# A change to a kernel

A Trainium2 kernel in Tile for eight cores. Each change is traced through the code before it is run; then its result is given, and at the end why.

## The inputs

From the reference program:

~~~python
kernel_name = 'mk_adj_preln_d2_adj_512_aa432c'
def setup_float32(seed: int = 0):
    np.random.seed(seed)
    _w = jnp.asarray
    def _rec_inputs():
        import jax
        import jax.numpy as jnp
        _gk = jax.random.key(0)
        x = -0.0003929 + 0.9999 * jax.random.normal(jax.random.fold_in(_gk, 1), (32, 512, 512), jnp.float32)
        _w = (1.0 + jnp.arange(512, dtype=jnp.float32)) ** -0.5
        _w = _w / _w.mean()
        _pij = jnp.clip(0.03125 * _w[:, None] * _w[None, :], 0.0, 1.0)
        _a = jax.random.uniform(jax.random.fold_in(_gk, 2), (32, 512, 512)) < _pij
        _a = jnp.logical_or(_a, jnp.eye(512, dtype=bool))
        _af = _a.astype(jnp.float32)
        _af = _af * jax.random.uniform(jax.random.fold_in(_gk, 3), (32, 512, 512), jnp.float32, 0.05, 1)
        adj = _af
        _nm = jnp.ones((32, 512), dtype=bool)
        nodemask = jnp.where(_nm, 1.0, 0.0).astype(jnp.float32)
        return x, adj, nodemask
    x, adj, nodemask = _rec_inputs()
    def _L0_gnn_setup():
        import jax, jax.numpy as jnp
        import numpy as np
        EPS = 1e-06
        key = jax.random.key(0)
        k1, k2, k3 = jax.random.split(key, 3)
        B, N, F, O = (8, 4096, 512, 512)
        x = jax.random.normal(k1, (B, N, F), dtype=jnp.float32)
        adj = jax.random.uniform(k2, (B, N, N), dtype=jnp.float32)
        W = jax.random.normal(k3, (O, 2 * F), dtype=jnp.float32) * (1.0 / np.sqrt(2 * F))
        return {'x': x, 'adj': adj, 'W': W}
    _L0_gnn_all = _L0_gnn_setup()
    _L0_gnn_in = {k: v for k, v in _L0_gnn_all.items() if k in ('W', )}
    del _L0_gnn_all
    def _L1_gnn_setup():
        import jax, jax.numpy as jnp
        import numpy as np
        B, N, IN_DIM, ATT_DIM = (2, 8192, 512, 512)
        key = jax.random.key(0)
        k1, k2, k3, k4 = jax.random.split(key, 4)
        X = jax.random.normal(k1, (B, N, IN_DIM), dtype=jnp.float32)
        adj = jax.random.uniform(k2, (B, N, N), dtype=jnp.float32)
        mask = jnp.ones((B, N), dtype=jnp.float32)
        Wqk = jax.random.normal(k3, (IN_DIM, 2 * ATT_DIM), dtype=jnp.float32) / np.sqrt(IN_DIM)
        Wv = jax.random.normal(k4, (IN_DIM, IN_DIM), dtype=jnp.float32) / np.sqrt(IN_DIM)
        return {'X': X, 'adj': adj, 'mask': mask, 'Wqk': Wqk, 'Wv': Wv}
    _L1_gnn_all = _L1_gnn_setup()
    _L1_gnn_in = {k: v for k, v in _L1_gnn_all.items() if k in ('Wqk', 'Wv', )}
    del _L1_gnn_all
    return {
        "x": x,
        "adj": adj,
        "nodemask": nodemask,
        "L0_gnn_W": _L0_gnn_in["W"],
        "L1_gnn_Wqk": _L1_gnn_in["Wqk"],
        "L1_gnn_Wv": _L1_gnn_in["Wv"],
    }
def setup_inputs():
    return {k: jnp.asarray(v).astype(jnp.bfloat16) for k, v in setup_float32(0).items()}
~~~

## The kernel

This version passes the check below.

~~~python
from concourse import bass, mybir
from concourse.masks import make_identity
from concourse.libnrt import PhysicalAddress, get_dma_mask_from_physical
from concourse.replica_groups import logical_to_physical_core_id
BF = mybir.dt.bfloat16
F32 = mybir.dt.float32
ACTF = mybir.ActivationFunctionType
ALU = mybir.AluOpType
NB = 4
C = 4
P = 128
N = 512
KB = 1024
HELD = 256
ALL = ("core_a", "core_b", "hbm")
def input_shard_spec():
    return {
        "x": (ALL, None, None),
        "adj": (ALL, None, None),
        "nodemask": (ALL, None),
    }
def _sender_masks(arm):
    base = arm.logical - arm.logical % 8
    root = logical_to_physical_core_id(base)
    masks = [get_dma_mask_from_physical(logical_to_physical_core_id(base + r), root) for r in range(8)]
    return PhysicalAddress.from_phys(root), masks
def kernel(tc, ins, outs):
    from contextlib import ExitStack
    with ExitStack() as ctx:
        _kernel(ctx, tc, ins, outs[0])
def _kernel(ctx, tc, ins, out):
    nc = tc.nc
    x, adj, nodemask = ins["x"], ins["adj"], ins["nodemask"]
    w0, wqk, wv = ins["L0_gnn_W"], ins["L1_gnn_Wqk"], ins["L1_gnn_Wv"]
    inv_scale = float(N) ** -0.5
    const = ctx.enter_context(tc.sbuf_pool(name="const", bufs=1))
    keep = ctx.enter_context(tc.sbuf_pool(name="keep", bufs=1))
    big = ctx.enter_context(tc.sbuf_pool(name="big", bufs=1))
    sm = ctx.enter_context(tc.sbuf_pool(name="sm", bufs=2))
    psum = ctx.enter_context(tc.psum_pool(name="ps", bufs=7))
    psmall = ctx.enter_context(tc.psum_pool(name="pss", bufs=1))
    pid = nc.sync.partition_id()
    is0 = pid == 0
    is0a = nc.scalar.partition_id() == 0
    Z = 56 * KB
    def early(shape, name, kb):
        return big.tile(shape, BF, name=name, offset=Z + kb * KB)
    w0t = early([P, 2 * C, N], "w0t", 0)
    wqkt = early([P, 2 * C, N], "wqkt", 8)
    xs = [early([P, C, N], f"x{b}", 16 + 4 * b) for b in range(NB)]
    ats = [keep.tile([P, C, N], BF, name=f"at{b}") for b in range(NB)]
    x1s = [keep.tile([P, C, N], BF, name=f"x1_{b}") for b in range(NB)]
    h1s = [keep.tile([P, C, N], BF, name=f"h1_{b}") for b in range(NB)]
    h1ts = [keep.tile([P, C * C, P], BF, name=f"h1t{b}") for b in range(NB)]
    wvs = const.tile([P, C, N], BF, name="wvs")
    m = const.tile([P, C, N], BF, name="m")
    maskr = const.tile([NB * C, P], BF, name="maskr")
    maskc = const.tile([P, NB * C], F32, name="maskc")
    nmask = const.tile([P, NB * C], F32, name="nmask")
    epsc = const.tile([P, 1], F32, name="epsc")
    nc.vector.memset(epsc[:], 1e-5)
    def dma_t(out_ap, in_ap):
        return nc.sync.dma_start_transpose(out=out_ap, in_=in_ap)
    def rows_of(t, b):
        return t[b].rearrange("(c p) f -> p c f", p=P)
    def load_x(b):
        return nc.sync.dma_start(out=xs[b][:], in_=rows_of(x, b))
    def load_adj(b):
        return nc.sync.dma_start(out=h1s[b][:], in_=rows_of(adj, b))
    for c, queue in enumerate([nc.sync, nc.scalar, nc.sync, nc.scalar]):
        queue.dma_start(out=xs[0][:, c, :], in_=rows_of(x, 0)[:, c, :])
    nc.scalar.dma_start(out=maskr[:], in_=nodemask[:, :].rearrange("b (c p) -> (b c) p", p=P))
    nc.scalar.preload_act_table_set("natural_log_exp_and_others")
    for d in (C, C + 2):
        dma_t(w0t[:, d : d + 2, :], w0[:, d * P : (d + 2) * P])
    for d in (0, 2):
        for k in (0, C):
            dma_t(wqkt[:, k + d : k + d + 2, :], wqk[:, (k + d) * P : (k + d + 2) * P])
        if d == 0:
            load_x(1)
    dma_t(w0t[:, :C, :], w0[:, :N])
    load_adj(1)
    dma_t(ats[0][:], adj[0])
    load_x(2)
    identb = const.tile([P, P], BF, name="identb")
    make_identity(nc, identb[:])
    identf = const.tile([P, P], F32, name="identf")
    make_identity(nc, identf[:])
    ones = const.tile([P, 1], BF, name="ones")
    nc.vector.memset(ones[:], 1.0)
    warm = const.tile([P, N], BF, name="warm")
    nc.vector.memset(warm[:], 0.0)
    pw = psum.tile([P, N], F32, name="pw", tag="mm")
    for _ in range(8):
        nc.tensor.matmul(pw[:], warm[:, :P], warm[:], start=True, stop=True)
    def in_order(insts):
        for a, b in zip(insts, insts[1:]):
            tc.add_manual_dep(
                b.ins, a.ins.name,
                mybir.DependencyInfo(mybir.DependencyClass.NoSync, mybir.DependencyReason.DATA), reason="in_order",
            )
    def row_stats(src, mv, chunks, after=None):
        for c in chunks:
            st = sm.tile([P, 6], F32, name="st", bufs=4)
            bn = nc.vector.bn_stats(out=st[:], in_=src[:, c, :])
            if c == 0 and after is not None:
                in_order([after, bn])
            nc.vector.bn_aggr(out=mv[:, c, :], in_=st[:])
    def center_relu(src, mv, dst, c):
        return nc.vector.tensor_scalar(
            out=dst[:, c, :], in0=src[:, c, :], scalar1=mv[:, c, 0:1], scalar2=0.0, op0=ALU.subtract, op1=ALU.max
        )
    def inv_std(mv, rs):
        ln = nc.scalar.activation(rs, mv[:, :, 1], ACTF.Ln, bias=epsc[:])
        return ln, nc.scalar.activation(rs, rs, ACTF.Exp, scale=-0.5)
    hts, rdegs, rs0s, rs1s = {}, {}, {}, {}
    def inv_deg(b, deg):
        rdeg = rdegs[b] = sm.tile([P, C], F32, name="rdeg")
        nc.vector.tensor_scalar(out=deg[:], in0=deg[:], scalar1=1e-6, scalar2=None, op0=ALU.max)
        nc.vector.reciprocal(rdeg[:], deg[:])
    def first_g():
        h = early([P, C, N], "h0", 32)
        ht = hts[0] = early([P, C * C, P], "ht0", 40)
        g = gs[0] = early([P, C, N], "g0", 48)
        mv = sm.tile([P, C, 2], F32, name="mv")
        rs = rs0s[0] = const.tile([P, C], F32, name="rs0")
        stats, aggrs, relus, copies = [], [], [], []
        for k in range(C):
            st = sm.tile([P, 6], F32, name="st", bufs=4)
            stats.append(nc.vector.bn_stats(out=st[:], in_=xs[0][:, k, :]))
            aggrs.append(nc.vector.bn_aggr(out=mv[:, k, :], in_=st[:]))
            relus.append(center_relu(xs[0], mv, h, k))
            pt = psum.tile([P, N], BF, name="pt0", tag="mm")
            for f in range(C):
                nc.tensor.transpose(pt[:, f * P : (f + 1) * P], h[:, k, f * P : (f + 1) * P], identb[:])
            copies.append(
                nc.scalar.copy(ht[:, k * C : (k + 1) * C, :], pt[:].rearrange("p (a b) -> p a b", a=C))
            )
            if k:
                g_chunk_mm(ht, k - 1)
        g_chunk_mm(ht, C - 1)
        ln, _ = inv_std(mv[:], rs[:])
        in_order(copies + [ln])
        order = stats[:1]
        for k in range(C):
            order += [aggrs[k]] + stats[k + 1 : k + 2] + [relus[k]]
        in_order(order)
        outs0 = [g_chunk_out(g, i, rs) for i in range(C)]
        in_order(outs0)
        return outs0[-1]
    def prep0(b, act_after=None, dve_after=None):
        h = early([P, C, N], f"h{b}", 32 + 4 * (b % 2))
        ht = hts[b] = early([P, C * C, P], f"ht{b}", 40 + 4 * (b % 2))
        mv = sm.tile([P, C, 2], F32, name="mv")
        rs = sm.tile([P, C], F32, name="rs")
        deg = sm.tile([P, C], F32, name="deg")
        row_stats(xs[b], mv, range(C), dve_after)
        ln, _ = inv_std(mv[:], rs[:])
        if act_after is not None:
            in_order([act_after, ln])
        for c in range(C):
            a = h1s[b][:, c, :]
            if b == 1 and c < 2:
                nc.vector.reduce_sum(out=deg[:, c : c + 1], in_=a, axis=mybir.AxisListType.X)
            else:
                nc.scalar.activation(a, a, ACTF.Copy, accum_out=deg[:, c : c + 1])
        inv_deg(b, deg)
        nc.vector.tensor_mul(rs[:], rs[:], deg[:])
        if b == 1:
            for c in range(C):
                center_relu(xs[b], mv, h, c)
                last = nc.vector.tensor_scalar_mul(h[:, c, :], h[:, c, :], rs[:, c : c + 1])
        else:
            nb = sm.tile([P, C], F32, name="nb")
            nc.vector.scalar_tensor_tensor(
                out=nb[:], in0=mv[:, :, 0], scalar=-1.0, in1=rs[:], op0=ALU.mult, op1=ALU.mult
            )
            for c in range(C):
                last = nc.scalar.activation(
                    h[:, c, :], xs[b][:, c, :], ACTF.Relu, bias=nb[:, c : c + 1], scale=rs[:, c : c + 1]
                )
        return last, dma_t(ht[:], h[:].rearrange("p c f -> p (c f)"))
    gs = {}
    pgs = {}
    def g_chunk_mm(ht, i):
        pg = pgs[i] = psum.tile([P, N], F32, name="pg", tag="mm")
        for f in range(C):
            nc.tensor.matmul(pg[:], ht[:, i * C + f, :], w0t[:, C + f, :], start=f == 0, stop=f == C - 1)
    def g_chunk_out(g, i, scale):
        return nc.scalar.activation(g[:, i, :], pgs[i][:], ACTF.Copy, scale=scale[:, i : i + 1])
    def layer0_g(b):
        g = gs[b] = early([P, C, N], f"g{b}", 48 + 4 * (b % 2))
        for i in range(C):
            g_chunk_mm(hts[b], i)
            g_chunk_out(g, i, rdegs[b])
    def layer0_first():
        at, ht, g = ats[0], hts[0], gs[0]
        x1 = x1s[0]
        for i in range(C):
            po = psum.tile([P, N], F32, name="po", tag="mm")
            for f in range(C):
                nc.tensor.matmul(po[:], ht[:, i * C + f, :], w0t[:, f, :], start=f == 0, stop=f == C - 1)
            nc.scalar.activation(x1[:, i, :], po[:], ACTF.Copy, scale=rs0s[0][:, i : i + 1])
        pd = psmall.tile([P, C], F32, name="pd", tag="small")
        for i in range(C):
            for j in range(C):
                nc.tensor.matmul(
                    pd[:, i : i + 1], at[:, j, i * P : (i + 1) * P], ones[:], start=j == 0, stop=j == C - 1
                )
        deg = sm.tile([P, C], F32, name="deg")
        nc.vector.tensor_copy(deg[:], pd[:])
        inv_deg(0, deg)
        for i in range(C):
            pa = psum.tile([P, N], F32, name="pa", tag="mm")
            for j in range(C):
                nc.tensor.matmul(
                    pa[:], at[:, j, i * P : (i + 1) * P], g[:, j, :], start=j == 0, stop=j == C - 1
                )
            y = sm.tile([P, N], BF, name="y")
            nc.vector.scalar_tensor_tensor(
                out=y[:], in0=pa[:], scalar=rdegs[0][:, i : i + 1], in1=x1[:, i, :], op0=ALU.mult, op1=ALU.add
            )
            nc.vector.tensor_scalar(out=x1[:, i, :], in0=y[:], scalar1=0.0, scalar2=None, op0=ALU.max)
            nc.gpsimd.tensor_add(x1[:, i, :], x1[:, i, :], xs[0][:, i, :])
    def layer0(b):
        at, ht, g = ats[b], hts[b], gs[b]
        for i in range(C):
            po = psum.tile([P, N], F32, name="po", tag="mm")
            for f in range(C):
                nc.tensor.matmul(po[:], ht[:, i * C + f, :], w0t[:, f, :], start=f == 0, stop=False)
            for j in range(C):
                nc.tensor.matmul(po[:], at[:, j, i * P : (i + 1) * P], g[:, j, :], start=False, stop=j == C - 1)
            y = sm.tile([P, N], BF, name="y")
            nc.scalar.activation(y[:], po[:], ACTF.Relu, scale=rdegs[b][:, i : i + 1])
            nc.vector.tensor_add(x1s[b][:, i, :], y[:], xs[b][:, i, :])
    def prep1(b):
        h1 = h1s[b]
        mv = sm.tile([P, C, 2], F32, name="mv")
        rs = rs1s[b] = const.tile([P, C], F32, name=f"rs1_{b}")
        mr = sm.tile([P, C], F32, name="mr")
        row_stats(x1s[b], mv, range(C))
        for c in range(C):
            center_relu(x1s[b], mv, h1, c)
        inv_std(mv[:], rs[:])
        nc.vector.tensor_mul(mr[:], maskc[:, b * C : (b + 1) * C], rs[:])
        dma_t(h1ts[b][:], h1[:].rearrange("p c f -> p (c f)"))
        for c in range(C):
            nc.gpsimd.tensor_scalar_mul(h1[:, c, :], h1[:, c, :], mr[:, c : c + 1])
    def setup_m():
        pqs = [psum.tile([P, N], F32, name="pq", tag="mm") for f in range(C)]
        for d in range(C):
            for f in range(C):
                nc.tensor.matmul(
                    pqs[f][:], wqkt[:, d, f * P : (f + 1) * P], wqkt[:, C + d, :], start=d == 0, stop=d == C - 1
                )
        for f in range(C):
            nc.scalar.copy(m[:, f, :], pqs[f][:])
    def setup_mask():
        pm = psmall.tile([P, NB * C], BF, name="pm", tag="small")
        nc.tensor.transpose(pm[:], maskr[:], identb[0 : NB * C, 0 : NB * C])
        nc.vector.tensor_copy(maskc[:], pm[:])
        nc.vector.tensor_scalar_mul(nmask[:], maskc[:], -inv_scale)
    sems_used = [0]
    def send(cc, b, i, cols):
        o = os[b]
        groups = [(1, 8)] if b < NB - 2 else [(1, 4), (4, 8)]
        sems = cc.sems[sems_used[0] : sems_used[0] + len(groups)]
        sem_first = sems_used[0] == 0
        sems_used[0] += len(groups)
        for arm in tc.SwitchCoreId([mybir.EngineType.Pool], n=128):
            root, masks = _sender_masks(arm)
            r = arm.logical % 8
            if r:
                sem = next(s for s, (lo, hi) in zip(sems, groups) if lo <= r < hi)
                cc.remote_dma(
                    recv[b][:, r - 1, i, cols], o[:, i, cols], remote_sem=sem, pid=root.pnc, routing_id=root.rid,
                    dma_engine_mask=masks[r],
                )
            else:
                if sem_first:
                    cc.wait_entry_barrier(synchronizes=[])
                for sem, (lo, hi) in zip(sems, groups):
                    cc.wait_inc(
                        sem, sum(k.bit_count() for k in masks[lo:hi]), acquire=[recv[b][:, lo - 1 : hi - 1, i, cols]]
                    )
        rows = slice(i * P, (i + 1) * P)
        nc.scalar.dma_start(out=out[b, rows, cols], in_=o[:, i, cols], cond=is0a)
        for lo, hi in groups:
            nc.sync.dma_start(
                out=out[NB * lo + b : NB * hi : NB, rows, cols].rearrange("r p f -> p r f"),
                in_=recv[b][:, lo - 1 : hi - 1, i, cols],
                cond=is0,
            )
    os = {}
    def layer1(b, cc, held):
        x1, at, h1, h1t = x1s[b], ats[b], h1s[b], h1ts[b]
        nm = sm.tile([P, C], F32, name="nm")
        nc.vector.tensor_mul(nm[:], nmask[:, b * C : (b + 1) * C], rs1s[b][:])
        w = sm.tile([P, C], F32, name="w")
        pr = psmall.tile([1, N], F32, name="pr", tag="small")
        mn = sm.tile([1, 1], F32, name="mn")
        def to_row(i):
            return nc.tensor.transpose(pr[:, i * P : (i + 1) * P], w[:, i : i + 1], identf[:])
        for i in range(C):
            rows = slice(i * P, (i + 1) * P)
            pt = psum.tile([P, N], F32, name="pt1", tag="mm")
            for f in range(C):
                nc.tensor.matmul(pt[:], h1t[:, i * C + f, :], m[:, f, :], start=f == 0, stop=f == C - 1)
            ts = sm.tile([P, N], F32, name="ts", tag="y0")
            nc.scalar.copy(ts[:], pt[:])
            if i:
                to_row(i - 1)
            pa = psum.tile([P, N], F32, name="pa1", tag="mm")
            for j in range(C):
                nc.tensor.matmul(pa[:], at[:, j, rows], h1[:, j, :], start=j == 0, stop=j == C - 1)
            junk = sm.tile([P, N], BF, name="junk", bufs=1)
            nc.vector.scalar_tensor_tensor(
                out=junk[:], in0=ts[:], scalar=nm[:, i : i + 1], in1=pa[:], op0=ALU.mult, op1=ALU.mult,
                accum_out=w[:, i : i + 1],
            )
        nc.vector.tensor_reduce(out=mn[:, 0:1], in_=pr[:, : (C - 1) * P], axis=mybir.AxisListType.X, op=ALU.min)
        p = sm.tile([P, C], F32, name="p")
        o = os[b] = keep.tile([P, C, N], BF, name="o", bufs=2)
        chain = []
        class VPart:
            def __init__(self, i, cols=slice(0, N)):
                self.i, self.cols, self.width = i, cols, cols.stop - cols.start
            def matmuls(self, fs):
                if fs[0] == 0:
                    self.pv = psum.tile([P, N], F32, name="pv", tag="mm")
                i = self.i
                return [
                    nc.tensor.matmul(
                        self.pv[:, : self.width], h1t[:, i * C + f, :], wvs[:, f, self.cols],
                        start=f == 0, stop=f == C - 1,
                    )
                    for f in fs
                ]
            def scaled(self):
                self.v = sm.tile([P, N], BF, name="vs", bufs=3)
                return nc.scalar.activation(
                    self.v[:, : self.width], self.pv[:, : self.width], ACTF.Copy,
                    scale=rs1s[b][:, self.i : self.i + 1],
                )
            def finish(self, p):
                i, cols = self.i, self.cols
                inst = nc.vector.scalar_tensor_tensor(
                    out=o[:, i, cols], in0=self.v[:, : self.width], scalar=p[:, i : i + 1], in1=x1[:, i, cols],
                    op0=ALU.mult, op1=ALU.add,
                )
                send(cc, b, i, cols)
                return inst
        every = range(C)
        parts = [VPart(i) for i in range(C - 1)] + [VPart(C - 1, slice(0, HELD))]
        v0, v1 = parts[:2]
        if held:
            chain += held.matmuls(every)
            held.scaled()
            chain += v0.matmuls(every[:2])
            rest = every[2:]
        else:
            chain += v0.matmuls(every[:3])
            rest = every[3:]
        chain.append(to_row(C - 1))
        mx = sm.tile([1, 1], F32, name="mx")
        last = sm.tile([1, P], F32, name="last")
        minimum = nc.vector.tensor_scalar(
            out=last[:], in0=pr[:, (C - 1) * P :], scalar1=0.0, scalar2=mn[:, 0:1], op0=ALU.add, op1=ALU.min,
            accum_out=mx[:],
        )
        e = sm.tile([1, N], BF, name="e", bufs=1)
        z = sm.tile([1, 1], F32, name="z")
        exp = nc.scalar.activation(e[:], pr[:], ACTF.Exp, bias=mx[:], scale=-1.0, accum_out=z[:])
        zr = sm.tile([1, 1], BF, name="zr")
        with nc.allow_low_precision("a factor of bf16 results"):
            nc.vector.reciprocal(zr[:], z[:])
        if held:
            in_order([minimum, held.finish(held.p)])
        chain += v0.matmuls(rest) + v1.matmuls(every)
        in_order([exp, v0.scaled()])
        if not held:
            chain += parts[2].matmuls(every[:1])
        pp = psmall.tile([P, C], F32, name="pp", tag="small")
        for i in range(C):
            chain.append(
                nc.tensor.matmul(pp[:, i : i + 1], e[:, i * P : (i + 1) * P], zr[:], start=True, stop=True)
            )
        v0.finish(pp)
        nc.vector.tensor_copy(p[:], pp[:])
        v1.scaled()
        v1.finish(p)
        for part in parts[2:]:
            done = part is parts[2] and not held
            chain += part.matmuls(every[1:] if done else every)
            part.scaled()
            part.finish(p)
        in_order(chain)
        held = VPart(C - 1, slice(HELD, N))
        held.p = p
        return held
    g0_done = first_g()
    setup_m()
    h1_done, h1_sent = prep0(1, act_after=g0_done)
    after_prep1 = tc.cur_priority
    load_adj(2)
    chain = [h1_sent, dma_t(ats[1][:], adj[1]), load_x(3), load_adj(3), dma_t(ats[2][:], adj[2])]
    layer0_first()
    after_first = tc.cur_priority
    layer0_g(1)
    with tc.high_priority(offset=tc.cur_priority - after_prep1):
        _, h2_sent = prep0(2, dve_after=h1_done)
    setup_mask()
    layer0(1)
    chain += [
        h2_sent,
        dma_t(ats[3][:], adj[3]),
        nc.sync.dma_start(out=wvs[:], in_=wv[:, :].rearrange("(c p) d -> p c d", p=P)),
    ]
    in_order(chain)
    layer0_g(2)
    prep1(0)
    with tc.high_priority(offset=tc.cur_priority - after_first):
        prep0(3)
    layer0(2)
    layer0_g(3)
    prep1(1)
    prep1(2)
    layer0(3)
    prep1(3)
    fence = const.tile([P, NB], BF, name="fence")
    for b in range(NB):
        nc.gpsimd.tensor_copy(fence[:, b : b + 1], h1ts[b][:, C * C - 1, P - 1 : P])
    recv = [big.tile([P, 7, C, N], BF, name=f"recv{b}", offset=28 * KB * b) for b in range(NB)]
    with tc.collective(
        replica_groups=[list(range(8))], shared_outs=[t[:] for t in recv], sems=6 * (C + 1)
    ) as cc:
        held = None
        for b in range(NB):
            held = layer1(b, cc, held)
        held.matmuls(range(C))
        held.scaled()
        held.finish(held.p)
~~~

## The check

Each version is built for the chip and then run in the instruction-level simulator with its race detector on. The run must end, and the outputs must be finite and agree with the reference within bounds. A version can fail by a data race, a semaphore race, a deadlock, NaN or inf, wrong values, a read of memory that it has not written, or a refusal by the build. The simulator fills memory that was never written with NaN and refuses most reads of bytes that still belong to an earlier tile. Tile gives a tile its slot at its first write; tiles of one tag take their slots in the order in which the code first writes them, while other ready work may be reordered; a deadlock over slots is found when the kernel is built.

## Change 1, to the kernel above

~~~diff
--- before.py
+++ after.py
@@ -99,10 +99,12 @@
                 b.ins, a.ins.name,
                 mybir.DependencyInfo(mybir.DependencyClass.NoSync, mybir.DependencyReason.DATA), reason="in_order",
             )
-    def row_stats(src, mv, chunks, after=None):
+    def row_stats(src, mv, chunks, after=None, name=None):
         for c in chunks:
             st = sm.tile([P, 6], F32, name="st", bufs=4)
             bn = nc.vector.bn_stats(out=st[:], in_=src[:, c, :])
+            if name:
+                note(name, bn)
             if c == 0 and after is not None:
                 in_order([after, bn])
             nc.vector.bn_aggr(out=mv[:, c, :], in_=st[:])
@@ -113,11 +115,15 @@
     def inv_std(mv, rs):
         ln = nc.scalar.activation(rs, mv[:, :, 1], ACTF.Ln, bias=epsc[:])
         return ln, nc.scalar.activation(rs, rs, ACTF.Exp, scale=-0.5)
+    steps = {}
+    def note(name, inst):
+        steps.setdefault(name, []).append(inst)
+        return inst
     hts, rdegs, rs0s, rs1s = {}, {}, {}, {}
     def inv_deg(b, deg):
         rdeg = rdegs[b] = sm.tile([P, C], F32, name="rdeg")
-        nc.vector.tensor_scalar(out=deg[:], in0=deg[:], scalar1=1e-6, scalar2=None, op0=ALU.max)
-        nc.vector.reciprocal(rdeg[:], deg[:])
+        note(f"inv{b}", nc.vector.tensor_scalar(out=deg[:], in0=deg[:], scalar1=1e-6, scalar2=None, op0=ALU.max))
+        note(f"inv{b}", nc.vector.reciprocal(rdeg[:], deg[:]))
     def first_g():
         h = early([P, C, N], "h0", 32)
         ht = hts[0] = early([P, C * C, P], "ht0", 40)
@@ -163,22 +169,24 @@
             if b == 1 and c < 2:
                 nc.vector.reduce_sum(out=deg[:, c : c + 1], in_=a, axis=mybir.AxisListType.X)
             else:
-                nc.scalar.activation(a, a, ACTF.Copy, accum_out=deg[:, c : c + 1])
+                note(f"deg{b}", nc.scalar.activation(a, a, ACTF.Copy, accum_out=deg[:, c : c + 1]))
         inv_deg(b, deg)
-        nc.vector.tensor_mul(rs[:], rs[:], deg[:])
+        note(f"inv{b}", nc.vector.tensor_mul(rs[:], rs[:], deg[:]))
         if b == 1:
             for c in range(C):
                 center_relu(xs[b], mv, h, c)
                 last = nc.vector.tensor_scalar_mul(h[:, c, :], h[:, c, :], rs[:, c : c + 1])
         else:
             nb = sm.tile([P, C], F32, name="nb")
-            nc.vector.scalar_tensor_tensor(
+            negated = nc.vector.scalar_tensor_tensor(
                 out=nb[:], in0=mv[:, :, 0], scalar=-1.0, in1=rs[:], op0=ALU.mult, op1=ALU.mult
             )
+            note(f"inv{b}", negated)
             for c in range(C):
                 last = nc.scalar.activation(
                     h[:, c, :], xs[b][:, c, :], ACTF.Relu, bias=nb[:, c : c + 1], scale=rs[:, c : c + 1]
                 )
+                note(f"h{b}", last)
         return last, dma_t(ht[:], h[:].rearrange("p c f -> p (c f)"))
     gs = {}
     pgs = {}
@@ -192,7 +200,7 @@
         g = gs[b] = early([P, C, N], f"g{b}", 48 + 4 * (b % 2))
         for i in range(C):
             g_chunk_mm(hts[b], i)
-            g_chunk_out(g, i, rdegs[b])
+            note(f"g{b}", g_chunk_out(g, i, rdegs[b]))
     def layer0_first():
         at, ht, g = ats[0], hts[0], gs[0]
         x1 = x1s[0]
@@ -200,7 +208,7 @@
             po = psum.tile([P, N], F32, name="po", tag="mm")
             for f in range(C):
                 nc.tensor.matmul(po[:], ht[:, i * C + f, :], w0t[:, f, :], start=f == 0, stop=f == C - 1)
-            nc.scalar.activation(x1[:, i, :], po[:], ACTF.Copy, scale=rs0s[0][:, i : i + 1])
+            note("y0", nc.scalar.activation(x1[:, i, :], po[:], ACTF.Copy, scale=rs0s[0][:, i : i + 1]))
         pd = psmall.tile([P, C], F32, name="pd", tag="small")
         for i in range(C):
             for j in range(C):
@@ -217,10 +225,11 @@
                     pa[:], at[:, j, i * P : (i + 1) * P], g[:, j, :], start=j == 0, stop=j == C - 1
                 )
             y = sm.tile([P, N], BF, name="y")
-            nc.vector.scalar_tensor_tensor(
+            total = nc.vector.scalar_tensor_tensor(
                 out=y[:], in0=pa[:], scalar=rdegs[0][:, i : i + 1], in1=x1[:, i, :], op0=ALU.mult, op1=ALU.add
             )
-            nc.vector.tensor_scalar(out=x1[:, i, :], in0=y[:], scalar1=0.0, scalar2=None, op0=ALU.max)
+            note("sum0", total)
+            note("sum0", nc.vector.tensor_scalar(out=x1[:, i, :], in0=y[:], scalar1=0.0, scalar2=None, op0=ALU.max))
             nc.gpsimd.tensor_add(x1[:, i, :], x1[:, i, :], xs[0][:, i, :])
     def layer0(b):
         at, ht, g = ats[b], hts[b], gs[b]
@@ -231,14 +240,14 @@
             for j in range(C):
                 nc.tensor.matmul(po[:], at[:, j, i * P : (i + 1) * P], g[:, j, :], start=False, stop=j == C - 1)
             y = sm.tile([P, N], BF, name="y")
-            nc.scalar.activation(y[:], po[:], ACTF.Relu, scale=rdegs[b][:, i : i + 1])
+            note(f"y{b}", nc.scalar.activation(y[:], po[:], ACTF.Relu, scale=rdegs[b][:, i : i + 1]))
             nc.vector.tensor_add(x1s[b][:, i, :], y[:], xs[b][:, i, :])
     def prep1(b):
         h1 = h1s[b]
         mv = sm.tile([P, C, 2], F32, name="mv")
         rs = rs1s[b] = const.tile([P, C], F32, name=f"rs1_{b}")
         mr = sm.tile([P, C], F32, name="mr")
-        row_stats(x1s[b], mv, range(C))
+        row_stats(x1s[b], mv, range(C), name=f"stats1_{b}")
         for c in range(C):
             center_relu(x1s[b], mv, h1, c)
         inv_std(mv[:], rs[:])
@@ -427,6 +436,13 @@
     prep1(2)
     layer0(3)
     prep1(3)
+    g1, g2, h2, h3, y1, y2 = (steps[k] for k in ("g1", "g2", "h2", "h3", "y1", "y2"))
+    in_order(
+        steps["y0"] + steps["deg2"] + [g1[0], g1[1], h2[0], g1[2], h2[1], g1[3], h2[2], h2[3]]
+        + y1[:1] + steps["deg3"][:2] + y1[1:2] + steps["deg3"][2:] + y1[2:]
+        + [g2[0], g2[1], h3[0], g2[2], h3[1], g2[3], h3[2], h3[3]] + y2
+    )
+    in_order(steps["inv0"] + steps["sum0"][:4] + steps["inv2"] + steps["sum0"][4:] + steps["stats1_0"])
     fence = const.tile([P, NB], BF, name="fence")
     for b in range(NB):
         nc.gpsimd.tensor_copy(fence[:, b : b + 1], h1ts[b][:, C * C - 1, P - 1 : P])
~~~

### Trace

1. Hunks, in order.
   - `row_stats` gains `name`, and `note(name, bn)` records each `bn_stats`.
   - `steps` and `note` are added. `inv_deg` records its two VectorE instructions under `inv{b}`. The tag `rdeg` is allocated here, in `sm`.
   - `prep0` records the ScalarE degree sums (`deg{b}`), `tensor_mul` on `rs` and the `nb` instruction (`inv{b}`), and the ScalarE Relu instructions (`h{b}`).
   - `layer0_g` records `g{b}`; `layer0_first` records `y0` and `sum0`; `layer0` records `y{b}`.
   - `prep1` passes `stats1_{b}`.
   - After `prep1(3)`, two `in_order` calls add one chain on ScalarE and one on VectorE.
   - No tile, shape, bank, semaphore or operand changes.

2. Names. `note` is defined after `row_stats`, but it is looked up when `row_stats` runs. The first `row_stats` call is in `prep0(1)`, after `steps = {}`. `inv_deg` and `layer0_g` also run later. The keys read at the end are `g1 g2 h2 h3 y1 y2 y0 deg2 deg3 inv0 inv2 sum0 stats1_0`. Each is filled by a call made before `prep1(3)` returns. No KeyError follows.

3. List lengths.
   - `y0`: 4, one per `i`. `deg2` and `deg3`: 4 each, since `b == 1 and c < 2` is false for them.
   - `g1`, `g2`, `h2`, `h3`, `y1`, `y2`: 4 each, and every index 0..3 is used once.
   - `inv0`: 2 (max, reciprocal), because `layer0_first` calls only `inv_deg`.
   - `inv2`: 4 (max, reciprocal, `tensor_mul`, `negated`).
   - `sum0`: 8, alternating `total` and the max for `i` = 0..3. So `[:4]` is `i` = 0, 1 and `[4:]` is `i` = 2, 3.
   - `stats1_0`: 4.

   No instruction occurs twice in a chain, so the chains have no self-loop.

4. Are edges against code order allowed? `g1[0]` is emitted in `layer0_g(1)`, before `prep0(2)` emits `deg2`, and the chain puts `deg2` first. The base kernel has such edges too: `first_g` orders `stats[k+1]` before `relus[k]`, and `relus[0]` is emitted first. The form is therefore usable. What decides is whether edges, data dependencies and slots close a cycle.

5. ScalarE chain against data. `h2[0]` needs `rs` and `nb` of `prep0(2)`, which come from `inv2`, which needs all four `deg2`. `deg2` precedes `h2` in the chain. `g1[i]` needs `hts[1]`, `w0t` and `rdegs[1]`, none of which comes from `h2`. `y1` needs `ats[1]`, `g1` and `rdegs[1]`. `g2` needs `hts[2]`, the transpose of `h2`, which is earlier. `deg3` reads `h1s[3]`, a DMA load. By data alone this order is consistent.

6. VectorE chain against data. The order is `inv0`, `sum0` for `i` = 0, 1, `inv2`, `sum0` for `i` = 2, 3, `stats1_0`. `sum0` needs `rdegs[0]`, `x1` from `y0`, and matmuls on `ats[0]` and `gs[0]`. `inv2` needs `deg2`, which follows `y0` on ScalarE. `stats1_0` reads `x1s[0]` after the GpSimd add, which follows `sum0`. By data alone this is consistent too.

7. Slots are the remaining question: does a chain make one tile's first write wait for a release that lies behind it? Take `deg` first (`sm`, 2 slots). The order is `deg` of batch 1, of batch 0, of batch 2. Batch 1's `deg` is last read by `nc.vector.tensor_mul(rs[:], rs[:], deg[:])` in `prep0(1)`, which is in neither chain. It frees its slot for batch 2. That tag closes.

8. Now `rdeg`: `rdeg = rdegs[b] = sm.tile([P, C], F32, name="rdeg")`. The pool has `bufs=2` and the call passes no other count, so there are two slots. First writes in code order:
   - batch 1, from `prep0(1)`;
   - batch 0, from `layer0_first`;
   - batch 2, from `prep0(2)`;
   - batch 3, from `prep0(3)`.

   The third tile, batch 2's, needs one of the first two released.

9. Who holds the two slots? Batch 1's `rdeg` is read by `g_chunk_out(g, i, rdegs[b])` (`g1[0..3]`) and by `nc.scalar.activation(y[:], po[:], ACTF.Relu, scale=rdegs[b][:, i : i + 1])` in `layer0(1)`, so it lives until `y1[3]`. Batch 0's is read by `scalar=rdegs[0][:, i : i + 1]` in `layer0_first` for `i` = 0..3, so it lives until `sum0[6]`.

10. Route through batch 0's slot. The reciprocal writing batch 2's `rdeg` is `inv2[1]`. The chain places `inv2[0..3]` before `sum0[4]`, and `sum0[4]` before `sum0[6]`. So `inv2[1]` would need the slot released after `sum0[6]`, while `sum0[6]` comes after `inv2[1]`. That route is closed in a circle.

11. Route through batch 1's slot. It needs `y1[3]`. On the ScalarE chain `y1[0]` follows `h2[3]`. `h2` reads `rs` and `nb`, written by `inv2[2]` and `inv2[3]`, both chained behind `inv2[1]`. So `y1[3]` comes after `inv2[1]` as well. This route is also a circle.

12. Could another allocation order avoid it? Batch 0's reciprocal is `inv0[1]`, chained before `inv2`. Batch 1's is first in code, and tiles of one tag are first written in code order. Raising the priority of `prep0(2)` moves neither. All three `rdeg` tiles must be live together with two slots.

13. Why is the unmodified kernel not caught? Nothing there places `inv2` before `sum0` of `i` = 2, 3. All of `sum0` can finish, batch 0's `rdeg` is released, and batch 2's takes its slot. The split `steps["sum0"][:4] + steps["inv2"] + steps["sum0"][4:]` removes that exit.

14. Other tags, briefly. `y` (2 slots): batch 0's `i` = 2 tile needs the `i` = 0 tile released by `sum0[1]`, which is earlier. `nb` and `rs` each find a free slot for batch 2. The psum tag `mm` has seven slots; `sum0` of `i` = 2, 3 would hold two `pa` banks while `inv2` waits, which cannot help. No race or illegal operand arises from the added lines, since the edges only restrict order.

15. Weighing. The `rdeg` circle holds on every schedule and involves no timing. It is met while slots are given out, before any simulated instruction, so it precedes any value or race fault. The forecast is that the build reports a deadlock over slots, at batch 2's `rdeg` in `sm`.

Verdict before the run: it deadlocks (chance of passing: 4 in 100).

### Result

The version deadlocked.

~~~text
concourse.bass_interp.DeadlockException: Deadlock detected!
Tile rdeg_451 (needed by I-453, InstReciprocal from kernel.py::126) is waiting for a slot of tag 'rdeg' (without tag= or offset=, a tile's tag is its name) of pool 'sm' (bufs=2); all of that tag's slots are held by rdeg_303, rdeg_364.
Tile po_502 (needed by I-503, InstMatmult from kernel.py::239) is waiting for a slot of tag 'mm' of pool 'ps' (bufs=7); all of that tag's slots are held by pa_385, pa_394, pg_416, pg_422, po_466, po_478, po_490.
If the tiles on a line above must be live at the same time, raise bufs= for their tag or give some of them another tag.
Core 0, ins I-391, InstTensorScalarPtr from kernel.py::228 deadlocked waiting for instruction I-456, InstTensorScalarPtr from kernel.py::181 to start in instruction I-391
Core 0, ins I-392, InstTensorScalarPtr from kernel.py::232 deadlocked waiting for instruction I-391, InstTensorScalarPtr from kernel.py::228 to complete in instruction I-392
Core 0, ins I-393, InstTensorTensor from kernel.py::233 deadlocked waiting for instruction I-392, InstTensorScalarPtr from kernel.py::232 to complete in instruction I-393
Core 0, ins I-400, InstTensorScalarPtr from kernel.py::228 deadlocked waiting for instruction I-391, InstTensorScalarPtr from kernel.py::228 to start in instruction I-400
Core 0, ins I-400, InstTensorScalarPtr from kernel.py::228 deadlocked waiting for instruction I-392, InstTensorScalarPtr from kernel.py::232 to start in instruction I-400
Core 0, ins I-401, InstTensorScalarPtr from kernel.py::232 deadlocked waiting for instruction I-400, InstTensorScalarPtr from kernel.py::228 to complete in instruction I-401
Core 0, ins I-402, InstTensorTensor from kernel.py::233 deadlocked waiting for instruction I-401, InstTensorScalarPtr from kernel.py::232 to complete in instruction I-402
Core 0, ins I-421, InstActivation from kernel.py::198 deadlocked waiting for instruction I-457, InstActivation from kernel.py::186 to start in instruction I-421
[cut]
~~~

## Trying a fix

Steps 9 to 11 found this: `rdeg_451`, written by I-453, is batch 2's; `rdeg_303` and `rdeg_364` hold both slots for batches 1 and 0. I-391 waits for I-456. A third slot breaks both circles and keeps both chains. The printed message is cut.

~~~diff
--- before.py
+++ after.py
@@ -122,5 +122,5 @@
     hts, rdegs, rs0s, rs1s = {}, {}, {}, {}
     def inv_deg(b, deg):
-        rdeg = rdegs[b] = sm.tile([P, C], F32, name="rdeg")
+        rdeg = rdegs[b] = sm.tile([P, C], F32, name="rdeg", bufs=3)
         note(f"inv{b}", nc.vector.tensor_scalar(out=deg[:], in0=deg[:], scalar1=1e-6, scalar2=None, op0=ALU.max))
         note(f"inv{b}", nc.vector.reciprocal(rdeg[:], deg[:]))
~~~

Batch 2 gets the third slot, so `inv2` can finish and `sum0[4]` can follow. Batch 3 can take batch 0's slot after `sum0[6]`, which does not need batch 3. The `mm` line should clear with the `pa` reads. The padded slot adds 32 bytes per partition; about 700 bytes appear free. The remaining risk is a hidden circle through `mv`, `y` or overlapping `early` tiles, though their orders look consistent. Chance of passing: 90 in 100.

The patched version passed the check.

The pass confirms that a third `rdeg` slot suffices with both chains kept, that the space holds, and that no second fault lay behind this one in the check; the patched version was not run on a chip. The patch cures the fault for the check and adds no ordering edge. It gives up one small slot of SBUF in `sm`. Batch 3's tile still has to reuse a released slot.

## Why change 1 failed

The deciding rule is stated with the check: a tile takes its slot at its first write, so with every slot of its tag held it waits for a release. If each release is ordered behind that write, no order of instructions exists.

In the passing kernel no edge put `inv2` before the sums of `i` = 2 and 3, so batch 0's tile could be released first and two slots were enough.

On a chip. The build stops while the instructions are being ordered, so no program exists and nothing reaches a chip.

The trace in hindsight. The forecast of a deadlock was right, and by the real cause. Steps 8 to 11 decided it, and they hold. Step 14 foresaw the two held `pa` banks; the message adds that all seven `mm` slots fill, as a consequence of the halted chains. No step rested on left-out lines. The patched version, with `rdeg` alone raised to three slots and `mm` left at seven, passed, which bears out that the `mm` line was a consequence and that no other tag needed a slot.

To carry over. When ordering edges are added, list for each rotating tag the tiles that the new order makes live together, and compare that count with its `bufs`.
